# A change to a kernel

A Trainium2 kernel in Tile. Each change is traced through the code before it is run; then its result is given, and at the end why.

## The inputs

The reference program's inputs, by name, type and shape:

~~~text
x: float32 [4, 512, 512]
ctx_1024: float32 [4, 512, 256]
g_xattn: float32 [4]
g_ffn: float32 [4]
L0_xattn_in_proj_w: float32 [512, 256]
L0_xattn_conv_w: float32 [512, 1, 4]
L0_xattn_conv_b: float32 [512]
L0_xattn_x_proj_w: float32 [48, 512]
L0_xattn_dt_proj_w: float32 [512, 16]
L0_xattn_dt_proj_b: float32 [512]
L0_xattn_A_log: float32 [512, 16]
L0_xattn_D: float32 [512]
L0_ffn_w_gate: float32 [512, 2048]
L0_ffn_w_up: float32 [512, 2048]
L0_ffn_w_down: float32 [2048, 512]
L1_xattn_Wq: float32 [128, 256]
L1_xattn_bq: float32 [128]
L1_xattn_Wk: float32 [128, 256]
L1_xattn_bk: float32 [128]
L1_ffn_gate_w: float32 [1408, 512]
L1_ffn_up_w: float32 [1408, 512]
L1_ffn_down_w: float32 [512, 1408]
L1_ffn_gate_s: float32 [1408]
L1_ffn_up_s: float32 [1408]
L1_ffn_down_s: float32 [512]
L2_xattn_in_proj_w: float32 [512, 256]
L2_xattn_conv_w: float32 [512, 4]
L2_xattn_conv_b: float32 [512]
L2_xattn_x_proj_w: float32 [48, 512]
L2_xattn_dt_proj_w: float32 [512, 16]
L2_xattn_dt_proj_b: float32 [512]
L2_xattn_A_log: float32 [512, 16]
L2_xattn_D: float32 [512]
L2_ffn_gate_w: float32 [512, 1536]
L2_ffn_up_w: float32 [512, 1536]
L2_ffn_down_w: float32 [1536, 512]
L2_ffn_gate_scale: float32 [1536]
L2_ffn_up_scale: float32 [1536]
L2_ffn_down_scale: float32 [512]
L3_xattn_Wq: float32 [512, 2048]
L3_xattn_Wk: float32 [256, 2048]
L3_xattn_Wv: float32 [256, 2048]
L3_xattn_Wo: float32 [2048, 512]
L3_xattn_gq: float32 [128]
L3_xattn_gk: float32 [128]
L3_ffn_w1: float32 [2048, 512]
L3_ffn_b1: float32 [2048]
L3_ffn_gamma: float32 [2048]
L3_ffn_beta: float32 [2048]
L3_ffn_w2: float32 [512, 2048]
L3_ffn_b2: float32 [512]
~~~

## The kernel

This version passes the check below.

~~~python
import math
from contextlib import ExitStack, contextmanager
import concourse.bass as bass
import concourse.tile as tile
from concourse import mybir
from concourse._compat import with_exitstack
from concourse.masks import make_identity
F32 = mybir.dt.float32
FR = mybir.dt.float32r
BF = mybir.dt.bfloat16
F8 = mybir.dt.float8e4
I32 = mybir.dt.int32
AF = mybir.ActivationFunctionType
ALU = mybir.AluOpType
AX = mybir.AxisListType
PSUM = bass.MemoryType.PSUM
DRAM = bass.MemoryType.DRAM
ADD, SUB, MUL = ALU.add, ALU.subtract, ALU.mult
B, S, D, CD = 4, 512, 512, 256
NT = S // 128
NST = 16
HEADS = 16
EPS = 1e-5
MAGIC = 1.5 * 2.0**23
LP_K = 0.0052326900274688853004
LP = [
    (1.0093577340282977199, 1.1060625023771559725),
    (-1.4247358406733458876, 2.7021038989313971821),
    (-2.3216866705878227242, 0.4324069044169433609),
    (-0.082251842358894131528, 3.2574691114714844395),
]
PAR_M = {"conv": 0, "cb": 16, "db": 20, "D": 24, "A": 28}
PAR_MW = 92
PAR_BQ, PAR_BK = 184, 185
PAR_G1, PAR_U1 = 186, 197
PAR_G2, PAR_U2 = 208, 220
PAR_GQ, PAR_GK = 232, 233
PAR_W = 234
MARKS = []
@with_exitstack
def tile_flamingo(ctx: ExitStack, tc: tile.TileContext, I, out, phases=None):
    nc = tc.nc
    v, s, g, pe, sy = nc.vector, nc.scalar, nc.gpsimd, nc.tensor, nc.sync
    pool = lambda name, **k: ctx.enter_context(tc.tile_pool(name=name, **k))
    cp = pool("const", bufs=1)
    xp = pool("x", bufs=8)
    xtp = pool("xT", bufs=4)
    wp = pool("w", bufs=7)
    tp = pool("t", bufs=7)
    wrp = pool("wr", bufs=4)
    smp = pool("sm", bufs=6)
    dr = pool("dr", bufs=1, space=DRAM)
    mb_p = pool("mb", bufs=1, space=PSUM)
    banks = {}
    @contextmanager
    def psum(**tags):
        with tc.tile_pool(name=nm("ps"), bufs=1, space=PSUM) as p:
            banks["pool"], banks["tags"] = p, tags
            yield
    def bank(tag, name):
        return banks["pool"].tile([128, 512], F32, tag=tag, name=nm(name), bufs=banks["tags"][tag])
    uid = [0]
    def nm(base):
        uid[0] += 1
        return f"{base}_{uid[0]}"
    def T(p, shape, dt, tag, name=None):
        return p.tile(shape, dt, tag=tag, name=nm(name or tag))
    def mmps(name="mm"):
        return bank("mm", name)
    def accps(name="acc"):
        return bank("acc", name)
    def mbps(name="mb"):
        if "mb" in banks.get("tags", {}):
            return bank("mb", name)
        return T(mb_p, [128, 512], F32, "mb", name)
    def t2():
        return T(tp, [128, 512], F32, "t2")
    def small(n):
        return T(smp, [128, n], F32, "sm")
    def small3(n):
        return T(smp, [128, n], F32, "sm3")
    def mark(label):
        MARKS.append((uid[0], label))
    side, pres = [], []
    credit = [0.0, 0.0]
    RATE = (0.75, 0.25)
    def tick(w):
        for q, r, i in ((side, RATE[0], 0), (pres, RATE[1], 1)):
            credit[i] += w * r
            while q and credit[i] > 0 and not any(k == (*q[0][0], "pre") for k, _ in pres if q is side):
                try:
                    credit[i] -= next(q[0][1])
                except StopIteration:
                    q.pop(0)
            if not q:
                credit[i] = 0.0
    filler = []
    fcredit = [0.0]
    def fill(w):
        if not filler:
            return
        fcredit[0] += w
        while filler and fcredit[0] > 0:
            try:
                fcredit[0] -= next(filler[0])
            except StopIteration:
                filler.pop(0)
    def fill_all():
        while filler:
            list(filler.pop(0))
        fcredit[0] = 0.0
    def finish(key):
        for q in (pres, side):
            while any(k == key for k, _ in q):
                list(q[0][1])
                q.pop(0)
    ident = cp.tile([128, 128], F32, name="ident")
    make_identity(nc, ident)
    ident_b = cp.tile([128, 128], BF, name="ident_b")
    v.tensor_copy(ident_b, ident)
    mhalf = cp.tile([128, 16], F32, name="mhalf")
    g.memset(mhalf, -0.5)
    ones = cp.tile([128, 1], F32, name="ones")
    v.memset(ones, 1.0)
    par = cp.tile([128, PAR_W], F32, name="par")
    sy.dma_start(par, I["par"])
    lpb = cp.tile([128, 4], F32, name="lpb")
    for i in range(4):
        v.memset(lpb[:, i : i + 1], LP[i][0])
    gt = cp.tile([128, 8], F32, name="gt")
    sy.dma_start(gt[:, 0:4], I["g_xattn"].partition_broadcast(128))
    sy.dma_start(gt[:, 4:8], I["g_ffn"].partition_broadcast(128))
    tg = cp.tile([128, 8], F32, name="tg")
    s.activation(tg, gt, AF.Tanh)
    tgh = cp.tile([128, 8], F32, name="tgh")
    v.tensor_scalar(tgh, tg, 0.5, None, op0=MUL)
    nA, cw, cb = [], [], []
    for l in range(2):
        o = l * PAR_MW
        a = cp.tile([128, 64], F32, name=f"nA{l}")
        s.activation(a, par[:, o + PAR_M["A"] : o + PAR_M["A"] + 64], AF.Exp)
        v.tensor_scalar(a, a, -1.0, None, op0=MUL)
        nA.append(a)
        c = cp.tile([128, 20], F32, name=f"cw{l}")
        v.tensor_scalar(c, par[:, o : o + 20], 0.5, None, op0=MUL)
        cw.append(c)
    hg1 = cp.tile([128, 11], F32, name="hg1")
    v.tensor_scalar(hg1, par[:, PAR_G1 : PAR_G1 + 11], 0.5, None, op0=MUL)
    gu1 = cp.tile([128, 11], F32, name="gu1")
    v.tensor_tensor(gu1, hg1, par[:, PAR_U1 : PAR_U1 + 11], op=MUL)
    hg2 = cp.tile([128, 12], F32, name="hg2")
    v.tensor_scalar(hg2, par[:, PAR_G2 : PAR_G2 + 12], 0.5, None, op0=MUL)
    gu2 = cp.tile([128, 12], F32, name="gu2")
    v.tensor_tensor(gu2, hg2, par[:, PAR_U2 : PAR_U2 + 12], op=MUL)
    gqk = cp.tile([128, 1], F32, name="gqk")
    v.scalar_tensor_tensor(
        gqk, par[:, PAR_GQ : PAR_GQ + 1], 1.0 / math.sqrt(128.0), par[:, PAR_GK : PAR_GK + 1], op0=MUL, op1=MUL
    )
    def ds_rep(n, c):
        r = t2()
        sy.dma_start(r, I[n].partition_broadcast(128))
        v.tensor_scalar(r, r, tg[:, c : c + 1], None, op0=MUL)
        return r
    scr = {}
    def dram(key, shape, dt):
        t = dr.tile(shape, dt, name=nm("d" + key), tag=nm("d"))
        return t
    def split(dst, src, raw_in_psum=False, lo_eng=None):
        s.copy(dst[:, 0], src)
        (lo_eng or v).tensor_tensor(dst[:, 1], src, dst[:, 0], op=SUB)
    def unit(kind, i, cols=512, p=None, tag="w"):
        t = T(p or wp, [128, 2, cols], FR, tag)
        key = (kind, i)
        if key not in scr:
            raw = T(wrp, [128, 512], F32, "wr")
            sy.dma_start(raw[:, :cols], I[kind][i])
            split(t, raw[:, :cols], lo_eng=g)
            scr[key] = dram(kind, [128, 2 * cols], F32)
            sy.dma_start(scr[key], t.rearrange("p a c -> p (a c)").bitcast(F32))
        else:
            sy.dma_start(t.rearrange("p a c -> p (a c)").bitcast(F32), scr[key])
        return t
    def unit8(kind, i, pair):
        t = T(wp, [128, 2, 512], FR, "w")
        key = (kind, i)
        if key not in scr:
            for j in range(2):
                raw = T(wrp, [128, 512], F32, "wr")
                sy.dma_start(raw, I[pair[j][0]][pair[j][1]])
                m = t2()
                v.tensor_scalar(m.bitcast(I32), raw.bitcast(I32), 0x7F800000, None, op0=ALU.bitwise_and)
                v.tensor_scalar(m, m, 2.0**-6, 1.5 * 2.0**20, op0=ALU.max, op1=MUL)
                v.tensor_tensor(raw, raw, m, op=ADD)
                v.tensor_tensor(t[:, j], raw, m, op=SUB)
            scr[key] = dram(kind, [128, 1024], F32)
            sy.dma_start(scr[key], t.rearrange("p a c -> p (a c)").bitcast(F32))
        else:
            sy.dma_start(t.rearrange("p a c -> p (a c)").bitcast(F32), scr[key])
        return t
    def unit_dtw(l, p):
        t = T(p, [128, 1, 512], FR, "mt")
        key = ("dtw", l)
        if key not in scr:
            raw = T(wrp, [128, 512], F32, "wr")
            sy.dma_start(raw[:80], I[f"M{l}_dtw"])
            s.copy(t[:80, 0], raw[:80])
            v.tensor_tensor(t[32:48, 0], raw[32:48], t[32:48, 0], op=SUB)
            scr[key] = dram("dtw", [80, 512], F32)
            sy.dma_start(scr[key], t[:80, 0].bitcast(F32))
        else:
            sy.dma_start(t[:80, 0].bitcast(F32), scr[key])
        return t
    def rsqrt(a, n):
        g.tensor_tensor(a, a, mhalf[:, :n], op=ALU.pow)
    def mm3(ps, lh, ll, rh, rl, start, stop):
        pe.matmul(ps, lh, rh, start=start, stop=False)
        pe.matmul(ps, lh, rl, start=False, stop=False)
        pe.matmul(ps, ll, rh, start=False, stop=stop)
    xsc = [dr.tile([128, 512], F32, name=f"xsc{i}", tag=f"xsc{i}") for i in range(16)]
    def load_x(b, first=False):
        xs = []
        for t in range(NT):
            x = T(xp, [128, 512], F32, "x")
            sy.dma_start(x, I["x"][b * NT + t] if first else xsc[b * NT + t])
            xs.append(x)
        return xs
    def store_x(b, xs):
        mark("st")
        for t in range(NT):
            sy.dma_start(xsc[b * NT + t], xs[t])
    def ln_stats(xs, small=small):
        n = len(xs)
        st = small(6 * n)
        mv = small(2 * n)
        for t in range(n):
            v.bn_stats(st[:, 6 * t : 6 * t + 6], xs[t])
            v.bn_aggr(mv[:, 2 * t : 2 * t + 2], st[:, 6 * t : 6 * t + 6])
        rs = small(2 * n)
        mv2 = mv.rearrange("p (t c) -> p t c", c=2)
        v.tensor_scalar(rs[:, :n], mv2[:, :, 1], EPS, None, op0=ADD)
        rsqrt(rs[:, :n], n)
        v.scalar_tensor_tensor(rs[:, n:], mv2[:, :, 0], -1.0, rs[:, :n], op0=MUL, op1=MUL)
        return rs, mv
    def ln(xs):
        rs, _ = ln_stats(xs)
        zs = []
        for t in range(len(xs)):
            z = t2()
            s.activation(z, xs[t], AF.Identity, scale=rs[:, t : t + 1], bias=rs[:, len(xs) + t : len(xs) + t + 1])
            zs.append(z)
        return zs
    def ln_T(xs, ps_of=None):
        zs = ln(xs)
        r = []
        for k in range(4):
            ps = (ps_of or accps)("lnT")
            for t in range(NT):
                pe.transpose(ps[:, t * 128 : t * 128 + 128], zs[t][:, k * 128 : k * 128 + 128], ident)
            u = T(xtp, [128, 2, 512], FR, "xT")
            split(u, ps)
            r.append(u)
            tick(1.5)
        fill(12.5)
        return r
    def down(b, xs, hs, ws, upd):
        for t in range(NT):
            ps = accps("down")
            n = len(hs)
            c = slice(t * 128, t * 128 + 128)
            for i in range(n):
                mm3(ps, hs[i][:, 0, c], hs[i][:, 1, c], ws[i][:, 0], ws[i][:, 1], i == 0, i == n - 1)
            upd(xs[t], ps)
            tick(1.2)
    def down_acc(acc, h, wh, wl, first, last):
        for t in range(NT):
            c = slice(t * 128, t * 128 + 128)
            pe.matmul(acc[t], h[:, 0, c], wh, start=first, stop=False)
            if wl is not None:
                pe.matmul(acc[t], h[:, 0, c], wl, start=False, stop=False)
            pe.matmul(acc[t], h[:, 1, c], wh, start=False, stop=last)
    def upd_tg(col):
        def f(x, ps):
            v.scalar_tensor_tensor(x, ps, col, x, op0=MUL, op1=ADD)
        return f
    def upd_ds(rep):
        def f(x, ps):
            q = t2()
            v.tensor_tensor(q, ps, rep, op=MUL)
            v.tensor_tensor(x, x, q, op=ADD)
        return f
    ysc = {}
    xin = {}
    def mamba_in(l, b):
        mark(f"in{l}{b}")
        cu = [unit("ctxT", 2 * b + k) for k in range(2)]
        iw = [unit(f"M{l}_in", k) for k in range(2)]
        for d in range(4):
            ps = mmps("in")
            c = slice(d * 128, d * 128 + 128)
            for k in range(2):
                mm3(ps, iw[k][:, 0, c], iw[k][:, 1, c], cu[k][:, 0], cu[k][:, 1], k == 0, k == 1)
            x = t2()
            s.copy(x, ps)
            xin[l, b, d] = dram("xin", [128, 512], F32)
            sy.dma_start(xin[l, b, d], x)
    mst = {}
    def mamba_pre(l, b, mp):
        mark(f"pre{l}{b}")
        M = lambda tag, shape=(128, 512), dt=F32: T(mp, list(shape), dt, tag)
        po = l * PAR_MW
        ud = []
        for d in range(4):
            xi = M("mt")
            sy.dma_start(xi, xin[l, b, d])
            cv = mbps(f"cv{l}{b}x")
            s.activation(cv, xi, AF.Identity, scale=cw[l][:, d * 4 + 3 : d * 4 + 4], bias=cw[l][:, 16 + d : 17 + d])
            for j in (1, 2, 3):
                v.scalar_tensor_tensor(
                    cv[:, j:], xi[:, : 512 - j], cw[l][:, d * 4 + 3 - j : d * 4 + 4 - j], cv[:, j:], op0=MUL, op1=ADD
                )
            u = M("mt")
            s.activation(u, cv, AF.Tanh)
            v.scalar_tensor_tensor(u, u, 1.0, cv, op0=ADD, op1=MUL)
            ud.append(dram("u", [128, 512], F32))
            sy.dma_start(ud[d], u)
            yield 2.6
        xw = M("mt")
        sy.dma_start(xw[:, :320], I[f"M{l}_xp"][0])
        xd = mbps("xd")
        for d in range(4):
            u = M("mt")
            sy.dma_start(u, ud[d])
            c = slice(d * 80, d * 80 + 80)
            pe.matmul(xd[:80], xw[:, c], u, start=d == 0, stop=d == 3)
        xf = M("mt")
        s.copy(xf[:80], xd[:80])
        st = M("mt", (128, 512), FR)
        s.copy(st[:80], xd[:80])
        v.tensor_tensor(st[64:80], xd[64:80], st[64:80], op=SUB)
        bcd = dram("bc", [32, 512], F32)
        sy.dma_start(bcd[0:16], xf[16:32])
        sy.dma_start(bcd[16:32], xf[48:64])
        dw = unit_dtw(l, mp)
        ysc[l, b] = [dram("y", [128, 512], F32) for d in range(4)]
        sc = []
        tmp = dram("dtp", [128, 4, 512], F32)
        for d in range(4):
            ps = mbps("dtp")
            pe.matmul(ps, dw[:80, 0, d * 128 : d * 128 + 128], st[:80], start=True, stop=True)
            x = M("mt")
            s.activation(x, ps, AF.Identity, bias=par[:, po + PAR_M["db"] + d : po + PAR_M["db"] + d + 1])
            sy.dma_start(tmp[:, d], x)
        yield 1.0
        for d in range(4):
            dt = M("mt")
            sy.dma_start(dt, tmp[:, d])
            t = M("mt")
            s.activation(t, dt, AF.Abs)
            s.activation(t, t, AF.Exp, scale=-1.0)
            s.activation(dt, dt, AF.Relu)
            ac = M("mt")
            for i in range(4):
                q = mbps(f"sq{l}{b}x")
                s.activation(q, t, AF.Square, bias=lpb[:, i : i + 1])
                v.scalar_tensor_tensor(ac, q, LP[i][1], t if i == 0 else ac, op0=ADD, op1=MUL)
            v.scalar_tensor_tensor(dt, ac, LP_K, dt, op0=MUL, op1=ADD)
            r = [dram("st", [128, 512], F32) for i in range(2)]
            sy.dma_start(r[0], dt)
            u = M("mt")
            sy.dma_start(u, ud[d])
            g.tensor_tensor(dt, dt, u, op=MUL)
            sy.dma_start(r[1], dt)
            g.tensor_scalar(u, u, par[:, po + PAR_M["D"] + d : po + PAR_M["D"] + d + 1], 0.0, op0=MUL, op1=ADD)
            sy.dma_start(ysc[l, b][d], u)
            sc.append(r)
            yield 3.4
        mst[l, b] = bcd, sc
    def mamba_scan(l, b, mp, red):
        mark(f"scan{l}{b}")
        M = lambda tag, shape=(128, 512), dt=F32: T(mp, list(shape), dt, tag)
        bcd, sc = mst[l, b]
        dts, us, ys = [], [], []
        for d in range(4):
            for tag, r, src in (("dt", dts, sc[d][0]), ("du", us, sc[d][1]), ("y", ys, ysc[l, b][d])):
                x = M(tag)
                sy.dma_start(x, src)
                r.append(x)
        for n in range(NST):
            bc = M("bc", (128, 2, 512))
            sy.dma_start(bc, bcd.rearrange("(c n) l -> n c l", c=2)[n].partition_broadcast(128))
            for d in range(4):
                ps = mbps()
                s.activation(ps, dts[d], AF.Exp, scale=nA[l][:, d * 16 + n : d * 16 + n + 1])
                db = T(mp, [128, 512], F32, "db", f"db{l}{b}x")
                g.tensor_tensor(db, us[d], bc[:, 0], op=MUL)
                v.tensor_tensor_scan(ps, ps, db, 0.0, MUL, ADD)
                v.tensor_tensor(db, ps, bc[:, 1], op=MUL)
                red(d).tensor_tensor(ys[d], ys[d], db, op=ADD)
                yield 1.2
        for d in range(4):
            sy.dma_start(ysc[l, b][d], ys[d])
    def xmamba(l, b, xs):
        mark(f"X{l}{b}")
        zs = ln(xs)
        for d in range(4):
            th = t2()
            s.activation(th, zs[d], AF.Tanh, scale=0.5)
            v.scalar_tensor_tensor(zs[d], th, 1.0, zs[d], op0=ADD, op1=MUL)
            y = t2()
            sy.dma_start(y, ysc[l, b][d])
            g.tensor_tensor(zs[d], zs[d], y, op=MUL)
        for t in range(NT):
            ps = mmps("xm")
            for d in range(4):
                pe.transpose(ps[:, d * 128 : d * 128 + 128], zs[d][:, t * 128 : t * 128 + 128], ident)
            col = tgh[:, 2 * l : 2 * l + 1]
            v.scalar_tensor_tensor(xs[t], ps, col, xs[t], op0=MUL, op1=ADD)
        fill(12.5)
    def gate_up(xT, gh, uh, gl=None, ul=None):
        gp = mmps("gate")
        up = mmps("up")
        for ps, wh, wl in ((gp, gh, gl), (up, uh, ul)):
            for k in range(4):
                c = slice(k * 128, k * 128 + 128)
                pe.matmul(ps, wh[:, c], xT[k][:, 0], start=k == 0, stop=False)
                pe.matmul(ps, wh[:, c], xT[k][:, 1], start=False, stop=wl is None and k == 3)
                if wl is not None:
                    pe.matmul(ps, wl[:, c], xT[k][:, 0], start=False, stop=k == 3)
        return gp, up
    def l0f(b, xs):
        mark(f"L0F{b}")
        xT = ln_T(xs, mmps)
        with tc.tile_pool(name=nm("r0"), bufs=4) as rp:
            acc = []
            def masked(c, hf, ha):
                cm = {}
                for i in range(4):
                    for j in range(i + 1, 4):
                        m = rp.tile([128, 512], BF, tag="cm", name=nm("cm"), bufs=7)
                        v.tensor_tensor(m, ha[i], ha[j], op=ALU.is_ge)
                        cm[i, j] = m
                for i, (p1, p2, o2, p3, o3, cmp, thr) in enumerate(
                    (
                        ((0, 1), (0, 2), ADD, (0, 3), ADD, ALU.is_ge, 2.0),
                        ((1, 2), (1, 3), ADD, (0, 1), SUB, ALU.is_ge, 1.0),
                        ((2, 3), (0, 2), SUB, (1, 2), SUB, ALU.is_ge, 0.0),
                        ((0, 3), (1, 3), ADD, (2, 3), ADD, ALU.is_le, 1.0),
                    )
                ):
                    m = rp.tile([128, 512], BF, tag="cm", name=nm("cm"), bufs=7)
                    v.tensor_tensor(m, cm[p1], cm[p2], op=o2)
                    v.tensor_tensor(m, m, cm[p3], op=o3)
                    v.scalar_tensor_tensor(hf[i], m, thr, hf[i], op0=cmp, op1=MUL)
                    u = rp.tile([128, 2, 512], FR, tag="h", name=nm("h"), bufs=3)
                    split(u, hf[i])
                    yield 4 * c + i, u
            todo, ready = [], []
            def step():
                if ready:
                    i, u, w = ready.pop(0)
                    down_acc(acc, u, w[:, 0], w[:, 1], i == 0, i == 15)
                while todo:
                    try:
                        i, u = next(todo[0])
                    except StopIteration:
                        todo.pop(0)
                        continue
                    ready.append((i, u, unit("L0_d", i)))
                    break
            for c in range(4):
                hf, ha = [], []
                for j in range(4):
                    wg = unit("L0_g", 4 * c + j)
                    wu = unit("L0_u", 4 * c + j)
                    gp, up = gate_up(xT, wg[:, 0], wu[:, 0], wg[:, 1], wu[:, 1])
                    h = rp.tile([128, 512], F32, tag="hf", name=nm("hf"), bufs=8)
                    s.activation(h, gp, AF.Tanh, scale=0.5)
                    v.scalar_tensor_tensor(h, h, 1.0, gp, op0=ADD, op1=MUL)
                    v.tensor_tensor(h, up, h, op=MUL)
                    a = rp.tile([128, 512], F32, tag="ha", name=nm("ha"), bufs=4)
                    s.activation(a, h, AF.Abs)
                    hf.append(h)
                    ha.append(a)
                    if c == 1 and j == 0:
                        acc += [accps() for t in range(NT)]
                    step()
                    tick(3.7)
                todo.append(masked(c, hf, ha))
            while todo or ready:
                step()
            for t in range(NT):
                upd_tg(tgh[:, 4:5])(xs[t], acc[t])
    def act_mul(hp, gp, up, hg, gu):
        h = t2()
        s.activation(h, gp, AF.Tanh, scale=hg)
        v.scalar_tensor_tensor(h, h, 1.0, gp, op0=ADD, op1=MUL)
        v.scalar_tensor_tensor(h, up, gu, h, op0=MUL, op1=MUL)
        u = hp.tile([128, 2, 512], FR, tag="h", name=nm("h"), bufs=3)
        split(u, h)
        return u
    def l1f(b, xs):
        mark(f"L1F{b}")
        xT = ln_T(xs)
        rep = ds_rep("L1_ds", 5)
        acc = [accps() for t in range(NT)]
        prev = None
        with tc.tile_pool(name=nm("r1"), bufs=3) as hp:
            for i in range(12):
                if i < 11:
                    wg = unit("L1_g", i)
                    wu = unit("L1_u", i)
                    gp, up = gate_up(xT, wg[:, 0], wu[:, 0], wg[:, 1], wu[:, 1])
                    u = act_mul(hp, gp, up, hg1[:, i : i + 1], gu1[:, i : i + 1])
                if prev is not None:
                    w = unit("L1_d", i - 1)
                    down_acc(acc, prev, w[:, 0], w[:, 1], i == 1, i == 11)
                prev = u
                tick(5.3)
            for t in range(NT):
                upd_ds(rep)(xs[t], acc[t])
    def l2f(b, xs):
        mark(f"L2F{b}")
        xT = ln_T(xs, mmps)
        rep = ds_rep("L2_ds", 6)
        acc = [accps() for t in range(NT)]
        prev = None
        with tc.tile_pool(name=nm("r2"), bufs=3) as hp:
            for i in range(13):
                if i < 12:
                    w = unit8("L2_gu", i, (("L2_g", i), ("L2_u", i)))
                    gp, up = gate_up(xT, w[:, 0], w[:, 1])
                    u = act_mul(hp, gp, up, hg2[:, i : i + 1], gu2[:, i : i + 1])
                if prev is not None:
                    k = i - 1
                    if k % 2 == 0:
                        wd = unit8("L2_d", k, (("L2_d", k), ("L2_d", k + 1)))
                    down_acc(acc, prev, wd[:, k % 2], None, k == 0, k == 11)
                prev = u
                tick(3.0)
            for t in range(NT):
                upd_ds(rep)(xs[t], acc[t])
    def scores(rp, q, k, rq=None):
        pt = []
        for t in range(NT):
            ps = mmps("S")
            c = slice(t * 128, t * 128 + 128)
            mm3(ps, q[:, 0, c], q[:, 1, c], k[:, 0], k[:, 1], True, True)
            mx = small(4)
            v.tensor_reduce(mx[:, 0:1], ps, AX.X, ALU.max)
            r = rq[:, t : t + 1] if rq is not None else 1.0
            v.tensor_scalar(mx[:, 1:2], mx[:, 0:1], r, -1.0, op0=MUL, op1=MUL)
            p = rp.tile([128, 512], F32, tag="P", name=nm("P"), bufs=7)
            s.activation(p, ps, AF.Exp, scale=r, bias=mx[:, 1:2], accum_out=mx[:, 2:3])
            v.reciprocal(mx[:, 3:4], mx[:, 2:3])
            g.tensor_scalar(p, p, mx[:, 3:4], 0.0, op0=MUL, op1=ADD)
            pt.append(p)
        return pt
    def p_T(rp, pt, emit):
        for kt in range(NT):
            ps = accps("pT")
            for t in range(NT):
                pe.transpose(ps[:, t * 128 : t * 128 + 128], pt[t][:, kt * 128 : kt * 128 + 128], ident)
            u = rp.tile([128, 2, 512], FR, tag="pt", name=nm("pt"), bufs=2)
            split(u, ps)
            emit(kt, u)
    asc = {}
    def l1attn(b, rp):
        mark(f"A{b}")
        cu = [unit("ctxT", 2 * b + k) for k in range(2)]
        qk = []
        for j, (n, bc) in enumerate((("q", PAR_BQ), ("k", PAR_BK))):
            w = unit("L1_" + n, 0, cols=256)
            ps = mmps()
            for k in range(2):
                c = slice(k * 128, k * 128 + 128)
                mm3(ps, w[:, 0, c], w[:, 1, c], cu[k][:, 0], cu[k][:, 1], k == 0, k == 1)
            u = rp.tile([128, 2, 512], FR, tag=n, name=nm(n), bufs=2)
            bias = par[:, bc : bc + 1]
            s.activation(u[:, 0], ps, AF.Identity, bias=bias)
            v.scalar_tensor_tensor(u[:, 1], ps, bias, u[:, 0], op0=ADD, op1=SUB)
            qk.append(u)
        def emit(kt, u):
            asc[b, kt] = dram("at", [128, 1024], F32)
            sy.dma_start(asc[b, kt], u.rearrange("p a c -> p (a c)").bitcast(F32))
        p_T(rp, scores(rp, qk[0], qk[1]), emit)
    def l1x(b, xs):
        mark(f"L1x{b}")
        xT = ln_T(xs)
        at = []
        for kt in range(4):
            t = T(wp, [128, 2, 512], FR, "w")
            sy.dma_start(t.rearrange("p a c -> p (a c)").bitcast(F32), asc[b, kt])
            at.append(t)
        acc = [accps() for t in range(NT)]
        for k in range(4):
            down_acc(acc, xT[k], at[k][:, 0], at[k][:, 1], k == 0, k == 3)
        for t in range(NT):
            upd_tg(tg[:, 1:2])(xs[t], acc[t])
    kd, vd = {}, {}
    def kv(b, fp):
        cu = [unit("ctxT", 2 * b + k, p=fp, tag="fc") for k in range(2)]
        for qd in range(4):
            wk = [unit("L3_k", 2 * qd + k, p=fp, tag="fw") for k in range(2)]
            kn = []
            ss = small3(32)
            for kt in range(NT):
                ps = mmps("K")
                c = slice(kt * 128, kt * 128 + 128)
                for k in range(2):
                    mm3(ps, cu[k][:, 0, c], cu[k][:, 1, c], wk[k][:, 0], wk[k][:, 1], k == 0, k == 1)
                n = T(fp, [128, 512], F32, "kn")
                s.copy(n, ps)
                for j in range(4):
                    cj = slice(j * 128, j * 128 + 128)
                    s.activation(ps[:, cj], ps[:, cj], AF.Square, accum_out=ss[:, 4 * kt + j : 4 * kt + j + 1])
                kn.append(n)
                yield 1.3
            v.tensor_scalar(ss[:, 16:], ss[:, :16], 1.0 / 128, EPS, op0=MUL, op1=ADD)
            rsqrt(ss[:, 16:], 16)
            for kt in range(NT):
                n = kn[kt].rearrange("p (j c) -> p j c", j=4)
                r = ss[:, 16 + 4 * kt : 20 + 4 * kt].unsqueeze(2).to_broadcast([128, 4, 128])
                v.tensor_tensor(n, n, r, op=MUL)
            wv = [unit("L3_v", 2 * qd + k, p=fp, tag="fw") for k in range(2)]
            for kt in range(NT):
                ps = mmps("V")
                c = slice(kt * 128, kt * 128 + 128)
                for k in range(2):
                    mm3(ps, cu[k][:, 0, c], cu[k][:, 1, c], wv[k][:, 0], wv[k][:, 1], k == 0, k == 1)
                u = T(fp, [128, 2, 512], FR, "fo")
                split(u, ps)
                vd[b, qd, kt] = dram("v", [128, 1024], F32)
                sy.dma_start(vd[b, qd, kt], u.rearrange("p a c -> p (a c)").bitcast(F32))
                yield 1.3
            for j in range(4):
                ps = mmps("kT")
                for kt in range(NT):
                    pe.transpose(ps[:, kt * 128 : kt * 128 + 128], kn[kt][:, j * 128 : j * 128 + 128], ident)
                u = T(fp, [128, 2, 512], FR, "fo")
                s.activation(u[:, 0], ps, AF.Copy, scale=gqk)
                v.scalar_tensor_tensor(u[:, 1], ps, gqk, u[:, 0], op0=MUL, op1=SUB)
                kd[b, 4 * qd + j] = dram("k", [128, 1024], F32)
                sy.dma_start(kd[b, 4 * qd + j], u.rearrange("p a c -> p (a c)").bitcast(F32))
                yield 0.5
    def l3x(b, xs, xT):
        mark(f"L3x{b}")
        with tc.tile_pool(name=nm("r3"), bufs=2) as rp:
            def spilled(tag, src, bufs):
                u = rp.tile([128, 2, 512], FR, tag=tag, name=nm(tag), bufs=bufs)
                sy.dma_start(u.rearrange("p a c -> p (a c)").bitcast(F32), src)
                return u
            def qk(hd):
                ku = spilled("k", kd[b, hd], 2)
                wq = unit("L3_q", hd)
                ps = mmps("Q")
                for k in range(4):
                    c = slice(k * 128, k * 128 + 128)
                    mm3(ps, wq[:, 0, c], wq[:, 1, c], xT[k][:, 0], xT[k][:, 1], k == 0, k == 3)
                qu = rp.tile([128, 2, 512], FR, tag="q", name=nm("q"), bufs=2)
                split(qu, ps)
                sq = t2()
                s.activation(sq, ps, AF.Square)
                ps2 = accps("sq")
                for t in range(NT):
                    pe.matmul(ps2[:, t : t + 1], sq[:, t * 128 : t * 128 + 128], ones, start=True, stop=True)
                rq = small(4)
                v.tensor_scalar(rq, ps2[:, 0:4], 1.0 / 128, EPS, op0=MUL, op1=ADD)
                rsqrt(rq, 4)
                return qu, ku, rq
            def pv(hd, vs, pt):
                po = bank("po", "po")
                j = hd % 4
                def emit(kt, u):
                    c = slice(j * 128, j * 128 + 128)
                    mm3(po, vs[kt][:, 0, c], vs[kt][:, 1, c], u[:, 0], u[:, 1], kt == 0, kt == 3)
                p_T(rp, pt, emit)
                ou = rp.tile([128, 2, 512], FR, tag="h", name=nm("h"), bufs=5)
                split(ou, po)
                return ou
            vals = lambda qd: [spilled("v", vd[b, qd, kt], 4) for kt in range(NT)]
            nxt = qk(0)
            vs = vals(0)
            pt = scores(rp, *nxt)
            nxt = qk(1)
            outs = []
            for hd in range(HEADS):
                outs.append(pv(hd, vs, pt))
                tick(2.5)
                if hd < HEADS - 1:
                    pt = scores(rp, *nxt)
                if hd < HEADS - 2:
                    nxt = qk(hd + 2)
                tick(2.5)
                if hd % 4 == 3:
                    if hd < HEADS - 1:
                        vs = vals(hd // 4 + 1)
                    ws = [unit("L3_o", hd - 3 + j) for j in range(4)]
                    down(b, xs, outs, ws, upd_tg(tg[:, 3:4]))
                    outs = []
    bl = {}
    def l3f_prep(mp):
        mark("w3")
        def raw2(n, i):
            r = T(mp, [128, 2, 512], F32, "bc")
            for j in range(2):
                sy.dma_start(r[:, j], I["L3_" + n][i + j])
            return r
        for n in ("w1", "w2"):
            sm = T(cp, [128, 8], F32, "sum" + n)
            for i in range(8):
                raw = raw2(n, 2 * i)
                s.activation(raw, raw, AF.Abs, accum_out=sm[:, i : i + 1])
                yield 0.3
            tot = T(cp, [128, 4], F32, "tot" + n)
            v.tensor_reduce(tot[:, 0:1], sm, AX.X, ADD)
            g.partition_all_reduce(tot[:, 1:2], tot[:, 0:1], channels=128, reduce_op=bass.bass_isa.ReduceOp.add)
            v.tensor_scalar(tot[:, 2:3], tot[:, 1:2], 1.0 / (2048 * 512), EPS, op0=MUL, op1=ALU.max)
            v.reciprocal(tot[:, 3:4], tot[:, 2:3])
            bl[n, "mean"] = tot[:, 2:3]
            for u in range(4):
                q = T(mp, [128, 4, 512], F8, "mt")
                for i in range(2):
                    raw = raw2(n, 4 * u + 2 * i)
                    v.tensor_scalar(raw, raw, tot[:, 3:4], 1.0, op0=MUL, op1=ALU.min)
                    v.tensor_scalar(raw, raw, -1.0, MAGIC, op0=ALU.max, op1=ADD)
                    v.tensor_scalar(q[:, 2 * i : 2 * i + 2], raw, -MAGIC, None, op0=ADD, saturate=False)
                    yield 2.0
                bl[n, u] = dram("q" + n, [128, 2048], F8)
                sy.dma_start(bl[n, u], q.rearrange("p a c -> p (a c)"))
    def act_quant_scale(x, n, apply_abs_in, out_sc, wmean):
        v.tensor_scalar(out_sc[:, 2:3], apply_abs_in, EPS, None, op0=ALU.max)
        v.reciprocal(out_sc[:, 3:4], out_sc[:, 2:3])
        v.tensor_scalar(out_sc[:, 0:1], out_sc[:, 3:4], 127.0, None, op0=MUL)
        v.scalar_tensor_tensor(out_sc[:, 1:2], out_sc[:, 2:3], 1.0 / 127.0, wmean, op0=MUL, op1=MUL)
    def l3f_weights(lp):
        ws = {}
        for n in ("w1", "w2"):
            for u in range(4):
                t = lp.tile([128, 4, 512], F8, name=f"q{n}{u}", bufs=1)
                sy.dma_start(t.rearrange("p a c -> p (a c)"), bl[n, u])
                ws[n, u] = t
        return ws
    def l3f(b, lp, ws, ps_of=mbps):
        mark(f"L3F{b}")
        def rep(n, f, w=1024):
            r = lp.tile([128, 1024], F32, tag="rep", name=nm("rep"), bufs=2)
            sy.dma_start(r[:, :w], I["L3_" + n][w * f : w * f + w].partition_broadcast(128))
            return r[:, :w]
        def turned(x, pool_tag, bufs):
            pb = ps_of("pb").bitcast(BF)[:, :512]
            for k in range(4):
                pe.transpose(pb[:, k * 128 : k * 128 + 128], x[:, k * 128 : k * 128 + 128], ident_b)
            r = lp.tile([128, 512], BF, tag=pool_tag, name=nm(pool_tag), bufs=bufs)
            s.copy(r, pb)
            return r
        for t in range(NT):
            x = T(xp, [128, 512], F32, "x")
            sy.dma_start(x, xsc[b * NT + t])
            rs, _ = ln_stats([x], small3)
            y = T(lp, [128, 2048], F32, "Y")
            z = y[:, 0:512]
            s.activation(z, x, AF.Identity, scale=rs[:, 0:1], bias=rs[:, 1:2])
            sc = small3(8)
            v.tensor_reduce(sc[:, 4:5], z, AX.X, ALU.max, apply_absolute_value=True)
            act_quant_scale(z, 512, sc[:, 4:5], sc, bl["w1", "mean"])
            v.tensor_scalar(z, z, sc[:, 0:1], MAGIC, op0=MUL, op1=ADD)
            zb = T(lp, [128, 512], BF, "q16")
            v.tensor_scalar(zb, z, -MAGIC, 127.0, op0=ADD, op1=ALU.min)
            xq = turned(zb, "yT", 4)
            yield 2.5
            for f in range(4):
                c = slice(f * 512, f * 512 + 512)
                if f % 2 == 0:
                    b1r = rep("b1", f // 2)
                ps = ps_of("l1")
                for k in range(4):
                    pe.matmul(ps, xq[:, k * 128 : k * 128 + 128], ws["w1", k][:, f], start=k == 0, stop=k == 3)
                r = slice(f % 2 * 512, f % 2 * 512 + 512)
                v.scalar_tensor_tensor(y[:, c], ps, sc[:, 1:2], b1r[:, r], op0=MUL, op1=ADD)
                yield 0.7
            s.activation(y, y, AF.Gelu)
            st = small3(24)
            for f in range(4):
                v.bn_stats(st[:, 6 * f : 6 * f + 6], y[:, f * 512 : f * 512 + 512])
            m2 = small3(8)
            v.bn_aggr(m2[:, 0:2], st)
            v.tensor_scalar(m2[:, 2:3], m2[:, 1:2], EPS, None, op0=ADD)
            rsqrt(m2[:, 2:3], 1)
            v.scalar_tensor_tensor(m2[:, 3:4], m2[:, 0:1], -1.0, m2[:, 2:3], op0=MUL, op1=MUL)
            yield 2.7
            for f in range(2):
                c = slice(f * 1024, f * 1024 + 1024)
                s.activation(y[:, c], y[:, c], AF.Identity, scale=m2[:, 2:3], bias=m2[:, 3:4])
                g.tensor_tensor(y[:, c], y[:, c], rep("gamma", f), op=MUL)
                g.tensor_tensor(y[:, c], y[:, c], rep("beta", f), op=ADD)
            s2 = small3(8)
            for f in range(2):
                v.tensor_reduce(
                    s2[:, 5 + f : 6 + f], y[:, f * 1024 : f * 1024 + 1024], AX.X, ALU.max, apply_absolute_value=True
                )
            v.tensor_tensor(s2[:, 4:5], s2[:, 5:6], s2[:, 6:7], op=ALU.max)
            act_quant_scale(y, 2048, s2[:, 4:5], s2, bl["w2", "mean"])
            yield 2.7
            yqs = []
            for f in range(4):
                c = slice(f * 512, f * 512 + 512)
                v.tensor_scalar(y[:, c], y[:, c], s2[:, 0:1], MAGIC, op0=MUL, op1=ADD)
                qb = T(lp, [128, 512], BF, "q16")
                v.tensor_scalar(qb, y[:, c], -MAGIC, 127.0, op0=ADD, op1=ALU.min)
                yqs.append(turned(qb, "yT", 4))
                yield 0.7
            ps = ps_of("l2")
            for f in range(4):
                for k in range(4):
                    i = 4 * f + k
                    pe.matmul(
                        ps, yqs[f][:, k * 128 : k * 128 + 128], ws["w2", f][:, k], start=i == 0, stop=i == 15
                    )
            o = y[:, 0:512]
            v.scalar_tensor_tensor(o, ps, s2[:, 1:2], rep("b2", 0, 512), op0=MUL, op1=ADD)
            v.scalar_tensor_tensor(x, o, tg[:, 7:8], x, op0=MUL, op1=ADD)
            sy.dma_start(out[b * NT + t], x)
            yield 1.4
    P = phases or "full"
    mctx = ExitStack()
    mp = mctx.enter_context(tc.tile_pool(name="m", bufs=4))
    mbufs = {"bc": 2, "mt": 4, "db": 3, "fc": 2, "fw": 2, "kn": 4, "fo": 2}
    _T = T
    def T(p, shape, dt, tag, name=None):
        if tag in mbufs:
            return p.tile(shape, dt, tag=tag, name=nm(name or tag), bufs=mbufs[tag])
        return _T(p, shape, dt, tag, name)
    on_g = lambda d: g
    on_both = lambda d: v if d % 2 else g
    def f01(b):
        with tc.tile_pool(name=nm("f"), bufs=2) as fp, psum(mm=3, acc=4):
            filler.append(kv(b, fp))
            xs = load_x(b, True)
            xmamba(0, b, xs)
            l0f(b, xs)
            l1x(b, xs)
            l1f(b, xs)
            store_x(b, xs)
            fill_all()
    def f23(b):
        xs = load_x(b)
        with psum(mm=3, acc=4):
            xmamba(1, b, xs)
            l2f(b, xs)
            xT = ln_T(xs)
        with psum(mm=4, acc=2, po=1):
            l3x(b, xs, xT)
        store_x(b, xs)
    if P == "full":
        order = ((0, 1), (1, 0), (0, 2), (1, 1), (0, 3), (1, 2), (1, 3))
        with psum(mm=2, acc=2, mb=3):
            mamba_in(0, 0)
            list(mamba_pre(0, 0, mp))
            list(mamba_scan(0, 0, mp, on_both))
            for l, b in order:
                mamba_in(l, b)
            for l in range(2):
                unit_dtw(l, mp)
            list(mamba_pre(0, 1, mp))
            with tc.tile_pool(name="ra", bufs=2) as rp:
                for b in range(B):
                    l1attn(b, rp)
        for l, b in order:
            side.append(((l, b), mamba_scan(l, b, mp, on_g)))
            if (l, b) != (0, 1):
                pres.append(((l, b, "pre"), mamba_pre(l, b, mp)))
        side.append((("w3",), l3f_prep(mp)))
        f01(0)
        finish((0, 1))
        finish((1, 0, "pre"))
        f01(1)
        finish((1, 0))
        finish((0, 2, "pre"))
        f23(0)
        finish((0, 2))
        finish((1, 1, "pre"))
        f01(2)
        finish((1, 1))
        finish((0, 3, "pre"))
        f23(1)
        finish((0, 3))
        finish((1, 2, "pre"))
        f01(3)
        finish((1, 2))
        finish((1, 3, "pre"))
        f23(2)
        finish((1, 3))
        finish(("w3",))
        mctx.close()
        with tc.tile_pool(name="l3f", bufs=2) as lp:
            ws3 = l3f_weights(lp)
            for b in range(3):
                side.append(((b,), l3f(b, lp, ws3)))
            f23(3)
            finish((2,))
            with psum(t=7):
                list(l3f(3, lp, ws3, lambda n: bank("t", n)))
    else:
        xs = load_x(0, True)
        A, Bk = dict(mm=2, acc=4), dict(mm=3, acc=2, po=1)
        for ph in P.split(","):
            if ph == "m0":
                with psum(**A):
                    mamba_in(0, 0)
                    list(mamba_pre(0, 0, mp)), list(mamba_scan(0, 0, mp, on_both))
                    xmamba(0, 0, xs)
            elif ph == "m2":
                with psum(**A):
                    mamba_in(1, 0)
                    list(mamba_pre(1, 0, mp)), list(mamba_scan(1, 0, mp, on_g))
                    xmamba(1, 0, xs)
            elif ph == "l0f":
                with psum(**A):
                    l0f(0, xs)
            elif ph == "l1x":
                with tc.tile_pool(name="ra", bufs=2) as rp, psum(mm=3, acc=3):
                    l1attn(0, rp)
                with psum(**A):
                    l1x(0, xs)
            elif ph == "l1f":
                with psum(**A):
                    l1f(0, xs)
            elif ph == "l2f":
                with psum(**A):
                    l2f(0, xs)
            elif ph == "l3x":
                with tc.tile_pool(name=nm("f"), bufs=2) as fp, psum(**A):
                    list(kv(0, fp))
                    xT = ln_T(xs)
                with psum(**Bk):
                    l3x(0, xs, xT)
            elif ph == "l3f":
                store_x(0, xs)
                list(l3f_prep(mp))
                mctx.close()
                with tc.tile_pool(name="l3f", bufs=2) as lp, psum(t=7):
                    list(l3f(0, lp, l3f_weights(lp), lambda n: bank("t", n)))
        if "l3f" not in P:
            for t in range(NT):
                sy.dma_start(out[t], xs[t])
            mctx.close()
def _layout(i):
    import numpy as np
    o = {}
    o["x"] = i["x"].reshape(16, 128, 512)
    o["ctxT"] = i["ctx_1024"].transpose(0, 2, 1).reshape(8, 128, 512)
    o["g_xattn"] = i["g_xattn"]
    o["g_ffn"] = i["g_ffn"]
    col = lambda a: a.reshape(-1, 128).T
    cols = []
    for l, p in ((0, "L0_xattn_"), (1, "L2_xattn_")):
        o[f"M{l}_in"] = i[p + "in_proj_w"].T.reshape(2, 128, 512)
        xw = i[p + "x_proj_w"]
        xw = np.concatenate([xw[0:16], xw[16:32], xw[0:16], xw[32:48], xw[0:16]], 0).T
        o[f"M{l}_xp"] = xw.reshape(4, 128, 80).transpose(1, 0, 2).reshape(1, 128, 320)
        dw = np.zeros((80, 512), np.float32)
        for r in (0, 32, 64):
            dw[r : r + 16] = i[p + "dt_proj_w"].T
        o[f"M{l}_dtw"] = dw
        cols.append(i[p + "conv_w"].reshape(4, 128, 4).transpose(1, 0, 2).reshape(128, 16))
        cols += [col(i[p + "conv_b"]), col(i[p + "dt_proj_b"]), col(i[p + "D"])]
        cols.append(i[p + "A_log"].reshape(4, 128, 16).transpose(1, 0, 2).reshape(128, 64))
    cols += [col(i["L1_xattn_bq"]), col(i["L1_xattn_bk"])]
    cols += [col(i["L1_ffn_gate_s"]), col(i["L1_ffn_up_s"])]
    cols += [col(i["L2_ffn_gate_scale"]), col(i["L2_ffn_up_scale"])]
    cols += [col(i["L3_xattn_gq"]), col(i["L3_xattn_gk"])]
    o["par"] = np.concatenate(cols, 1)
    assert o["par"].shape == (128, PAR_W)
    def kblk(w):
        K, N = w.shape
        return w.reshape(K // 128, 128, N // 128, 128).transpose(2, 1, 0, 3).reshape(N // 128, 128, K)
    def quad(w):
        return w.reshape(512, 4, 128, 4).transpose(0, 1, 3, 2).reshape(512, 2048)
    o["L0_g"] = kblk(quad(i["L0_ffn_w_gate"]))
    o["L0_u"] = kblk(quad(i["L0_ffn_w_up"]))
    o["L0_d"] = i["L0_ffn_w_down"].reshape(4, 128, 4, 512).transpose(0, 2, 1, 3).reshape(16, 128, 512)
    o["L1_q"] = kblk(i["L1_xattn_Wq"].T)
    o["L1_k"] = kblk(i["L1_xattn_Wk"].T)
    o["L1_g"] = kblk(i["L1_ffn_gate_w"].T)
    o["L1_u"] = kblk(i["L1_ffn_up_w"].T)
    o["L1_d"] = i["L1_ffn_down_w"].T.reshape(11, 128, 512)
    o["L1_ds"] = i["L1_ffn_down_s"]
    o["L2_g"] = kblk(i["L2_ffn_gate_w"])
    o["L2_u"] = kblk(i["L2_ffn_up_w"])
    o["L2_d"] = i["L2_ffn_down_w"].reshape(12, 128, 512)
    o["L2_ds"] = i["L2_ffn_down_scale"]
    o["L3_q"] = kblk(i["L3_xattn_Wq"])
    for n in "kv":
        o["L3_" + n] = i["L3_xattn_W" + n].reshape(2, 128, 4, 512).transpose(2, 0, 1, 3).reshape(8, 128, 512)
    o["L3_o"] = i["L3_xattn_Wo"].reshape(16, 128, 512)
    o["L3_w1"] = i["L3_ffn_w1"].T.reshape(4, 128, 4, 512).transpose(0, 2, 1, 3).reshape(16, 128, 512)
    o["L3_w2"] = i["L3_ffn_w2"].T.reshape(16, 128, 512)
    for n in ("b1", "gamma", "beta", "b2"):
        o["L3_" + n] = i["L3_ffn_" + n]
    return {k: np.ascontiguousarray(a) for k, a in o.items()}
def build(arrays, phases=None):
    import concourse.bacc as bacc
    nc = bacc.Bacc("TRN2", target_bir_lowering=False, num_devices=1)
    ins = {
        k: nc.dram_tensor(f"in_{k}_dram", a.shape, mybir.dt.from_np(a.dtype), kind="ExternalInput").ap()
        for k, a in arrays.items()
    }
    out = nc.dram_tensor("out_0_dram", (16, 128, 512), F32, kind="ExternalOutput").ap()
    with tile.TileContext(nc) as tc:
        tile_flamingo(tc, ins, out, phases)
    return nc
def kernel(**inputs):
    import numpy as np
    from concourse.bass_utils import run_bass_kernel_spmd
    arrays = _layout({k: np.asarray(a) for k, a in inputs.items()})
    nc = build(arrays)
    r = run_bass_kernel_spmd(nc, [{f"in_{k}_dram": a for k, a in arrays.items()}], core_ids=[0])
    return r.results[0]["out_0_dram"].reshape(B, S, D)
~~~

## The check

Each version is built for the chip and then run in the instruction-level simulator with its race detector on. The run must end, and the outputs must be finite and agree with the reference within bounds. A version can fail by a data race, a semaphore race, a deadlock, NaN or inf, wrong values, a read of memory that it has not written, or a refusal by the build. The simulator fills memory that was never written with NaN and refuses most reads of bytes that still belong to an earlier tile. Tile gives a tile its slot at its first write; tiles of one tag take their slots in the order in which the code first writes them, while other ready work may be reordered; a deadlock over slots is found when the kernel is built.

## Change 1, to the kernel above

~~~diff
--- before.py
+++ after.py
@@ -47,7 +47,6 @@
     xtp = pool("xT", bufs=4)
     wp = pool("w", bufs=7)
     tp = pool("t", bufs=7)
-    wrp = pool("wr", bufs=4)
     smp = pool("sm", bufs=6)
     dr = pool("dr", bufs=1, space=DRAM)
     mb_p = pool("mb", bufs=1, space=PSUM)
@@ -740,33 +739,44 @@
                 sy.dma_start(t.rearrange("p a c -> p (a c)"), bl[n, u])
                 ws[n, u] = t
         return ws
-    def l3f(b, lp, ws, ps_of=mbps):
+    def l3f(b, lp, ws, ps_of=mbps, tail=False):
         mark(f"L3F{b}")
+        nbuf = {"rep": 3, "Y": 2, "q16": 2, "qT": 1, "yT": 4}
+        if tail:
+            nbuf = {"rep": 1, "Y": 3, "q16": 4, "qT": 2, "yT": 8}
+        def L(tag, shape, dt):
+            return lp.tile(shape, dt, tag=tag, name=nm(tag), bufs=nbuf[tag])
+        kept = {}
         def rep(n, f, w=1024):
-            r = lp.tile([128, 1024], F32, tag="rep", name=nm("rep"), bufs=2)
+            if (n, f) in kept:
+                return kept[n, f]
+            tag = f"rep{n}{f}" if tail else "rep"
+            r = lp.tile([128, 1024], F32, tag=tag, name=nm("rep"), bufs=nbuf["rep"])
             sy.dma_start(r[:, :w], I["L3_" + n][w * f : w * f + w].partition_broadcast(128))
+            if tail:
+                kept[n, f] = r[:, :w]
             return r[:, :w]
-        def turned(x, pool_tag, bufs):
+        def turned(x, tag):
             pb = ps_of("pb").bitcast(BF)[:, :512]
             for k in range(4):
                 pe.transpose(pb[:, k * 128 : k * 128 + 128], x[:, k * 128 : k * 128 + 128], ident_b)
-            r = lp.tile([128, 512], BF, tag=pool_tag, name=nm(pool_tag), bufs=bufs)
+            r = L(tag, [128, 512], BF)
             s.copy(r, pb)
             return r
         for t in range(NT):
             x = T(xp, [128, 512], F32, "x")
             sy.dma_start(x, xsc[b * NT + t])
             rs, _ = ln_stats([x], small3)
-            y = T(lp, [128, 2048], F32, "Y")
+            y = L("Y", [128, 2048], F32)
             z = y[:, 0:512]
             s.activation(z, x, AF.Identity, scale=rs[:, 0:1], bias=rs[:, 1:2])
             sc = small3(8)
             v.tensor_reduce(sc[:, 4:5], z, AX.X, ALU.max, apply_absolute_value=True)
             act_quant_scale(z, 512, sc[:, 4:5], sc, bl["w1", "mean"])
             v.tensor_scalar(z, z, sc[:, 0:1], MAGIC, op0=MUL, op1=ADD)
-            zb = T(lp, [128, 512], BF, "q16")
+            zb = L("q16", [128, 512], BF)
             v.tensor_scalar(zb, z, -MAGIC, 127.0, op0=ADD, op1=ALU.min)
-            xq = turned(zb, "yT", 4)
+            xq = turned(zb, "qT")
             yield 2.5
             for f in range(4):
                 c = slice(f * 512, f * 512 + 512)
@@ -805,17 +815,14 @@
             for f in range(4):
                 c = slice(f * 512, f * 512 + 512)
                 v.tensor_scalar(y[:, c], y[:, c], s2[:, 0:1], MAGIC, op0=MUL, op1=ADD)
-                qb = T(lp, [128, 512], BF, "q16")
+                qb = L("q16", [128, 512], BF)
                 v.tensor_scalar(qb, y[:, c], -MAGIC, 127.0, op0=ADD, op1=ALU.min)
-                yqs.append(turned(qb, "yT", 4))
+                yqs.append(turned(qb, "yT"))
                 yield 0.7
             ps = ps_of("l2")
-            for f in range(4):
-                for k in range(4):
-                    i = 4 * f + k
-                    pe.matmul(
-                        ps, yqs[f][:, k * 128 : k * 128 + 128], ws["w2", f][:, k], start=i == 0, stop=i == 15
-                    )
+            for i in range(16):
+                f, k = i // 4, i % 4
+                pe.matmul(ps, yqs[f][:, k * 128 : k * 128 + 128], ws["w2", f][:, k], start=i == 0, stop=i == 15)
             o = y[:, 0:512]
             v.scalar_tensor_tensor(o, ps, s2[:, 1:2], rep("b2", 0, 512), op0=MUL, op1=ADD)
             v.scalar_tensor_tensor(x, o, tg[:, 7:8], x, op0=MUL, op1=ADD)
@@ -823,6 +830,7 @@
             yield 1.4
     P = phases or "full"
     mctx = ExitStack()
+    wrp = mctx.enter_context(tc.tile_pool(name="wr", bufs=4))
     mp = mctx.enter_context(tc.tile_pool(name="m", bufs=4))
     mbufs = {"bc": 2, "mt": 4, "db": 3, "fc": 2, "fw": 2, "kn": 4, "fo": 2}
     _T = T
@@ -898,8 +906,8 @@
                 side.append(((b,), l3f(b, lp, ws3)))
             f23(3)
             finish((2,))
-            with psum(t=7):
-                list(l3f(3, lp, ws3, lambda n: bank("t", n)))
+            with psum(t=7), tc.tile_pool(name="tail", bufs=2) as tp2:
+                list(l3f(3, tp2, ws3, lambda n: bank("t", n), True))
     else:
         xs = load_x(0, True)
         A, Bk = dict(mm=2, acc=4), dict(mm=3, acc=2, po=1)
@@ -939,7 +947,7 @@
                 list(l3f_prep(mp))
                 mctx.close()
                 with tc.tile_pool(name="l3f", bufs=2) as lp, psum(t=7):
-                    list(l3f(0, lp, l3f_weights(lp), lambda n: bank("t", n)))
+                    list(l3f(0, lp, l3f_weights(lp), lambda n: bank("t", n), True))
         if "l3f" not in P:
             for t in range(NT):
                 sy.dma_start(out[t], xs[t])
~~~

### Trace

1. Hunks in order.
- `wrp = pool("wr", bufs=4)` goes: 4 slots of 2 KiB leave the function-long stack.
- `l3f` gains `tail` and `nbuf`. `L` allocates with per-tag `bufs`.
- `rep` caches views in `kept` and gives each view its own tag when `tail` is set; otherwise tag `rep` has 3 slots.
- `turned` loses its count argument.
- "Y", "q16", "qT" and "yT" go through `L`; `xq` moves from tag yT to qT.
- The w2 matmul loop is flattened.
- `wrp` is reopened in `mctx`, before `m`.
- The last batch runs in a new pool "tail" (`tp2`) with `tail=True`; the l3f phase branch passes True too.

2. Is `wrp` defined whenever it is used? It is read inside `unit`, `unit8` and `unit_dtw`, closures over a local of `tile_flamingo`. The first call is `mamba_in(0, 0)` in the full branch, after the assignment beside `mp`. No setup code above it calls these functions; `ds_rep` uses `t2()`. The name is bound in time.

3. Is the pool used after `mctx.close()`? The close comes after `finish(("w3",))`, followed by `l3f_weights`, three `l3f` generators and `f23(3)`. `l3f` takes no `unit`. `f23(3)` runs `xmamba` (no unit), `l2f` and `l3x`. In `l2f` the keys are ("L2_gu", 0..11) and ("L2_d", 0,2,..,10); in `l3x` they are ("L3_q", 0..15) and ("L3_o", 0..15). `f23(0)` already visited every one: `range(13)` with `i < 12`, `k % 2 == 0`, `HEADS` = 16, and `hd - 3 + j` for hd = 3, 7, 11, 15. So `key not in scr` is false in `f23(3)` and only the reload branch runs, with no `T(wrp, ...)`. The kv generators, which also call `unit`, are emptied by `fill_all()` in each `f01`. The side list is empty of scans by then: the `finish` calls ran through ("w3",). No wr tile is taken after the close.

4. Closing order: `wr` is entered first and `m` second, so the ExitStack closes `m` and then `wr`. Pools opened above them ("ra", "f", "r0", "r1", "r2", "r3") have all closed by then. Stack discipline holds.

5. Space, in KiB per partition. Functions-long pools: x 8×2 = 16, xT 4×4 = 16, w 7×4 = 28, t 7×2 = 14, sm about 1.3, const about 2.8, together about 78.
- Before the close, wr 8 and m (mt 8, bc 8, dt 8, du 8, y 8, db 6 = 46) stand with the same neighbours as before; only their order changed, so that peak is unaltered.
- lp in the full run: weights 8×2 = 16, rep 3×4 = 12, Y 16, q16 2, qT 1, yT 4 = 51.
- With r3 (k 8, q 8, P 14, pt 8, h 20, v 16 = 74): 78 + 51 + 74 = 203. The earlier phase of the same run, 78 + 8 + 46 + 74 = 206, is larger. The Trainium skill's SBUF page gives about 208 KiB usable. 203 sits about 5 KiB under that, so bytes follow.
- Bytes: x 16384, xT 16384, w 28672, t 14336 = 75776; sm 6×96 + 6×128 = 1344; const: ident 512, ident_b 256, mhalf 64, ones 4, par 936, lpb 16, gt/tg/tgh 96, nA 512, cw 160, hg/gu 184, gqk 4, sums and tots 96 = 2840, a few hundred more with rounding. Base about 80000. lp 52224, r3 75776. Sum 208000 against about 212,800. It fits.
- Tail: seven rep tags (b1 0,1; gamma 0,1; beta 0,1; b2 0) 7×4 = 28, Y 24, q16 4, qT 2, yT 8 = 66. r3 has closed: 78 + 51 + 66 = 195. It fits.

6. Does `kept` ever return the wrong or overwritten data? `kept` is made per generator call, and in the tail only b = 3 runs. At t = 0, `rep("b1", 0)` writes tag repb10 and stores the view; f = 2 stores repb11; gamma, beta and b2 follow. At t = 1 to 3 the views come back with no new tile, so the single slot of each tag is never claimed again. For b2, w = 512: the DMA writes `r[:, :512]`, and the stored view is the same `[:, :512]`, matching `o`'s 512 columns. Columns 512 to 1023 are never read. The consumers (`v.scalar_tensor_tensor`, `g.tensor_tensor`) only read these views. With `tail` false `kept` stays empty, and every call fetches anew as formerly.

7. Non-tail slots. `b1r` for f = 0 lives over f = 0, 1; later reps have one reader each; 3 slots suffice in code order. `xq` in qT, one slot: written by `s.copy(r, pb)`, read by the 16 w1 matmuls of f = 0..3, free before the next t's copy. yT: four `turned` results per t, all alive until the w2 matmuls; four slots. At t = 1 the first yT waits for t = 0's matmuls, which lie earlier in code and depend on nothing later. q16: zb, then four qb, each read by its four transposes; two slots alternate.

8. Tail slots: Y 3 over four t values, so t = 3 takes t = 0's slot after its `x` update has read `o`. q16 4, qT 2 and yT 8 (two rounds of four) likewise wait only on earlier code. sm3 is unchanged: per t seven tiles (st, mv, rs, sc, st, m2, s2) over six slots; when s2 needs one, the first st is long dead. Could more Y overlap let sm3 block? Every wait points backward in code order, and first writes keep that order per tag, so no cycle forms.

9. PSUM: `psum(t=7)` and mb_p's one bank make 8, as before. In the tail `turned` views a "t" bank as BF and transposes BF data through `ident_b`; only the SBUF tag changed. Adding an SBUF pool to the same `with` leaves PSUM banks alone.

10. Flattened loop: i = 0 gives f, k = 0, 0, start; i = 5 gives 1, 1; i = 15 gives 3, 3, stop. These are the old pairs in the old order, one accumulation group, no extra start.

11. Names: every `L` tag (Y, q16, qT, yT) is a key of `nbuf`; `rep` uses `nbuf["rep"]`. Both `turned` callers pass two arguments. `ws3` tiles live in lp, which encloses tail. `xsc[12..15]` are written by `store_x(3, xs)` inside `f23(3)` before the tail's loads. No argument or tile is missing.

12. Weighing: no fault was found. The riskiest new access is a wr tile asked for after `mctx.close()`; `if key not in scr` with the keys filled in `f23(0)` closes it. The cached rep views come second, closed by one tag per (n, f) with one allocation each. The forecast is a pass; what doubt remains is about rounding of space and builder detail.

Verdict before the run: it passes the check (chance of passing: 92 in 100).

### Result

The version passed the check.

## Why change 1 passed

A near version deadlocked:

~~~text
DeadlockException: Deadlock detected!
Tile rep_7094_27363 (needed by I-27364, InstDMACopy from kernel.py::755) is waiting for a slot of tag 'rep' of pool 'l3f' (bufs=3); all of that tag's slots are held by rep_7049_27111, rep_7070_27216, rep_7078_27265.
Tile q16_7046_27098 (needed by I-27099, InstTensorScalarPtr from kernel.py::819) is waiting for a slot of tag 'q16' of pool 'l3f' (bufs=2); all of that tag's slots are held by q16_7040_27070, q16_7043_27084.
Tile pb_7041_27072 (needed by I-27073, InstMatmult from kernel.py::762) is waiting for a slot of tag 'mb' of pool 'mb' (bufs=1); all of that tag's slots are held by l2_7033_27027.
[cut]
~~~

From that version to this one:

~~~diff
--- before.py
+++ after.py
@@ -812,5 +812,5 @@
             act_quant_scale(y, 2048, s2[:, 4:5], s2, bl["w2", "mean"])
             yield 2.7
-            ps = None
+            yqs = []
             for f in range(4):
                 c = slice(f * 512, f * 512 + 512)
@@ -818,10 +818,10 @@
                 qb = L("q16", [128, 512], BF)
                 v.tensor_scalar(qb, y[:, c], -MAGIC, 127.0, op0=ADD, op1=ALU.min)
-                yq = turned(qb, "yT")
-                ps = ps or ps_of("l2")
-                for k in range(4):
-                    i = 4 * f + k
-                    pe.matmul(ps, yq[:, k * 128 : k * 128 + 128], ws["w2", f][:, k], start=i == 0, stop=i == 15)
+                yqs.append(turned(qb, "yT"))
                 yield 0.7
+            ps = ps_of("l2")
+            for i in range(16):
+                f, k = i // 4, i % 4
+                pe.matmul(ps, yqs[f][:, k * 128 : k * 128 + 128], ws["w2", f][:, k], start=i == 0, stop=i == 15)
             o = y[:, 0:512]
             v.scalar_tensor_tensor(o, ps, s2[:, 1:2], rep("b2", 0, 512), op0=MUL, op1=ADD)
~~~

The easiest place to break is the non-tail `l3f`. Neither `psum(mm=3, acc=4)` nor `psum(mm=4, acc=2, po=1)` in `f23(3)` has an "mb" tag, so `mbps` falls back to `mb_p`, one slot. `pb`, `l1` and `l2` all take that slot in turn.

`yqs.append(turned(qb, "yT"))` runs four times before `ps = ps_of("l2")`. Each `pb` is freed by its own `s.copy(r, pb)`. When `l2` takes the slot, the 16 matmuls and the `v.scalar_tensor_tensor` that reads `ps` need no further bank, and no `yield` lies between. Four "yT" slots hold the four results; `xq` sits in "qT".

The near version wrote `ps = ps or ps_of("l2")` inside the loop. After f = 0, `l2` holds the slot until the `v.scalar_tensor_tensor` that follows i = 15 has read it, but f = 1 calls `turned`, which needs a `pb`. The message shows it: `pb_7041_27072` waits on "mb", held by `l2_7033_27027`. The `q16` wait, and likely the `rep` wait, follow from that: `q16_7040_27070` cannot be released until its transposes into `pb_7041_27072` run. The message fits the rule that a slot is freed only after its tile's last access.

On a chip. No chip run of this version is shown, and a pass in the simulator leaves that open.

The trace in hindsight. The forecast was right. The run supports the space sum (208000 of about 212,800 bytes) and the closing of `wr`. No step tested the place that matters: step 9 counts banks, "`psum(t=7)` and mb_p's one bank make 8", but never asks who holds the single "mb" slot in the non-tail batches; step 10 checks only the matmul order. Step 7 closed "yT" correctly with four slots. Step 7 is false in "later reps have one reader each": the b1 view fetched at f = 2 is read at f = 2 and f = 3, so two. The three slots still suffice.

To carry over. When a change moves a PSUM accumulator's first write relative to helpers drawing from the same tag, count that tag's slots in every caller: with one slot, no helper whose result the accumulator's later matmuls need may need a bank between the accumulator's first write and its last read.
